# A change to a kernel

A Trainium2 kernel in raw Bass. Each change is traced through the code before it is run; then its result is given, and at the end why.

## The inputs

The reference program's inputs, by name, type and shape:

~~~text
x: float32 [4, 512, 512]
ctx_1024: float32 [4, 512, 256]
L0_attn_w_atten: float32 [1536, 512]
L0_attn_w_proj: float32 [512, 512]
L0_xattn_Wq: float32 [128, 256]
L0_xattn_bq: float32 [128]
L0_xattn_Wk: float32 [128, 256]
L0_xattn_bk: float32 [128]
L0_ffn_W_router: float32 [512, 8]
L0_ffn_We_gate: float32 [8, 512, 352]
L0_ffn_We_up: float32 [8, 512, 352]
L0_ffn_We_down: float32 [8, 352, 512]
L0_ffn_Ws_gate: float32 [512, 704]
L0_ffn_Ws_up: float32 [512, 704]
L0_ffn_Ws_down: float32 [704, 512]
~~~

## The kernel

This version passes the check below. Parts that the changes do not touch are left out, as marked.

~~~python
from contextlib import ExitStack
import numpy as np
import concourse.bass as bass
from concourse import mybir
P = 128
F32 = mybir.dt.float32
F32R = mybir.dt.float32r
I32 = mybir.dt.int32
ALU = mybir.AluOpType
ACT = mybir.ActivationFunctionType
AX_X = mybir.AxisListType.X
BATCHES, TOKENS, DIM = 4, 512, 512
CTX = 256
HEADS, HDIM = 16, 32
EXPERTS, EDIM = 8, 352
SHARED = 2
SLOTS = EXPERTS + SHARED
TT = TOKENS // P
TILES = BATCHES * TT
CC = DIM // P
GROUPS = HEADS * HDIM // P
GH = P // HDIM
STEPS = GROUPS * TT
BT = 256
BA = BT // P
BLOCKS = BATCHES * TOKENS // BT
ROUTED_BLOCKS = 2 * BLOCKS + EXPERTS - 1
SLOT_COLS = (ROUTED_BLOCKS + 1) * BA
GU_SIZE, D_SIZE = SLOTS * 2 * DIM * EDIM, SLOTS * EDIM * DIM
EXP_LAG, DIVIDE_LAG, TURN_LAG, WEIGH_LAG = 1, 2, 3, 4
HCHUNKS = [(f * P, min(P, EDIM - f * P)) for f in range((EDIM + P - 1) // P)]
NF = len(HCHUNKS)
EPS = 1e-5
SCALE = float(HDIM) ** -0.5
MASKED = -1e30
LOWEST = -3e38
def build(nc, x, ctxT, waT, wpT, wqT, wkT, bq, bk, wr, we, cosT, sinT, out):
    with ExitStack() as stack:
        def sb(name, shape, dt=F32):
            return stack.enter_context(nc.sbuf_tensor(name, shape, dt))
        def sem(name):
            return stack.enter_context(nc.semaphore(name))
# ... lines 43 to 48 left out
        xn3_d = nc.dram_tensor("xn3_d", [BATCHES * TOKENS, DIM], F32).ap()
        token_d = nc.dram_tensor("token_d", [SLOT_COLS * P, 1], I32).ap()
        y_d = nc.dram_tensor("y_d", [(ROUTED_BLOCKS + 1) * BT, DIM], F32).ap()
        attention = stack.enter_context(ExitStack())
        def sb(name, shape, dt=F32):
            return attention.enter_context(nc.sbuf_tensor(name, shape, dt))
# ... lines 55 to 101 left out
        def sb(name, shape, dt=F32):
            return stack.enter_context(nc.sbuf_tensor(name, shape, dt))
# ... lines 104 to 144 left out
        before = sb("before", [P, TILES + 1, EXPERTS])
# ... lines 146 to 157 left out
        ps = stack.enter_context(nc.psum_tensor("ps", [P, 8, 512], F32))
        S_BANK, T_BANK, O_BANK, QK_BANK, X_BANK = 0, 2, 4, 5, 6
        PROJ_BANKS = (S_BANK, S_BANK + 1, X_BANK, X_BANK + 1)
        NEXT_BANK = QK_BANK
        V_BANKS = (O_BANK, T_BANK, T_BANK + 1, O_BANK)
        XT_BANK, Y_BANK, COUNT_BANK = 3, 5, 7
        VALUES = {3 * t + at: (t, chunks) for t in range(TT) for at, chunks in enumerate(((0, 1), (2,), (3,)))}
        VALUE_COPIES = {3 * t + 3: t for t in range(TT)}
        QK_PLACES = {0: (0, (0, 1)), 1: (0, (2, 3)), 3: (1, (0, 1)), 4: (1, (2, 3))}
        ROPE_PLACES = {2: (0, (0,)), 4: (0, (1,)), 5: (1, (0,)), 7: (1, (1,))}
        CTX_QK = {1: 0, 2: 1}
        LN2_TURNS = {4: (0,), 5: (1,), 7: (2,), 8: (3,)}
        ENERGIES = {10: (0,), 11: (1,), 20: (2,), 21: (3,)}
        E_MAX, E_EXP, E_DIVIDE, E_TURN, E_COPY = 1, 2, 4, 5, 7
        MIXES = {28 + TT * t + c: (t, c) for t in range(TT) for c in range(TT)}
        MIX_ADDS = {28 + TT * t + TT: (t,) for t in range(TT)}
        LN2_SCALES = {0: 0, 1: 1, 2: 2, 3: 3}
        LN3_STATS = {33: 0, 37: 1, 41: 2, 45: 3}
        LN3_VARIANCE = 46
        LN3_SCALES = {48: 0, 49: 1, 50: 2, 51: 3}
        LN3_TURNS = {50: (0,), 51: (1,), 53: (2,), 54: (3,)}
        ROUTES = {56 + t: t for t in range(TT)}
        ROUTE, END_ROUTE = 64, 60
        CROSS_PLACES = END_ROUTE + 2
        NEXT_STATS = {22: (0, 1), 23: (2, 3)}
        NEXT_VARIANCE = 24
        NEXT_SCALES = {26: 0, 27: 1, 29: 2, 30: 3}
        NEXT_TURNS = {40: 0, 42: 1, 44: 2, 46: 3}
        NEXT_QK = 48
        PROJECTIONS = {64 + (GROUPS - 1) * t + g: (t, g) for t in range(TT) for g in range(GROUPS - 1)}
        SPLIT_PLACES = (56, 60, 64, 68, 72, 76)
        EARLY_BLOCKS, EARLY_PERIOD = 5, 7
        EARLY_GU = {1: 0, 2: 1, 3: 2}
        EARLY_TURN = 4
        EARLY_Y = {7: 0, 8: 1}
        EARLY_PLACES = (EARLY_BLOCKS - 1) * EARLY_PERIOD + 10
        COUNT_PLACE = CROSS_PLACES // 2
        def early(place, steps):
            for j in range(EARLY_BLOCKS):
                if place - j * EARLY_PERIOD in steps:
                    yield j, steps[place - j * EARLY_PERIOD]
        def later(steps, by):
            return {place + by: value for place, value in steps.items()}
        def second_ln(b):
            return b * 3 - 1
        def next_ln(b):
            return 1 if isinstance(b, int) and b == 0 else b * 3
        def third_ln(b, last):
            return b * 3 if last else b * 3 + 1
        def route_place(p):
            return END_ROUTE if isinstance(p, int) and p == BATCHES - 1 else ROUTE
        END_LN = 3 * BATCHES - 2
        def queries_keys(place, b, last, table):
            group, at = divmod(place, STEPS)
            if at in table and group + 1 < GROUPS:
                yield (b, group + 1) + table[at]
            if place - NEXT_QK in table and not last:
                yield (b + 1, 0) + table[place - NEXT_QK]
        x_loaded = sem("x_loaded")
        wa_loaded = sem("wa_loaded")
        tables_loaded = sem("tables_loaded")
        w_loaded = sem("w_loaded")
        ctx_loaded = sem("ctx_loaded")
# ... lines 221 to 286 left out
        def pass_wait(eng):
            eng.nop().then_inc(waited, 1)
        W_LOADS = 7
        STACK = 2 * 3 * GH * 16
        ROUTER_LINKS = 19
        ROPE_LINKS = 4
        def weight_chunks(gu, d):
            return ([gu[:, i:i + 2, :] for i in range(0, 2 * CC, 2)] +
                    [d[:, 0:NF - 1, :], d[0:HCHUNKS[-1][1], NF - 1, :]])
        WC = CC + 2
        RAW = 3 * 16
        def block_range(eng, e):
            lo = eng.value_load(first_i[0:1, bass.ds(e, 1)], min_val=0, max_val=ROUTED_BLOCKS - 1)
            hi = eng.value_load(first_i[0:1, bass.ds(e + 1, 1)], min_val=1, max_val=ROUTED_BLOCKS)
            return lo, hi
        x_v = x.rearrange("(b t p) d -> b p t d", p=P, t=TT)
        out_v = out.rearrange("(t p) d -> p t d", p=P)
        xn3_v = xn3_d.rearrange("(t p) d -> p t d", p=P)
        ctx_v = ctxT.rearrange("b (c p) n -> p (b c) n", p=P)
        NCTX = CTX // P
        block = stack.enter_context(nc.Block())
        @block.sync
        def _(sp):
            sp.dma_start(acc[:, 0:TT, :], x_v[0]).then_inc(x_loaded, 16)
            def load_context(p):
                sp.wait_ge(aT_done, p * TT)
                sp.dma_start(ctx_sb[:], ctx_v[:, bass.ds(p * NCTX, NCTX), :]).then_inc(ctx_loaded, 16)
            def stack_heads(b, g):
                for i, (stacks, parts) in enumerate(((qs, (rope_b, rope_b, rope_a)), (ks, (rope_b, rope_a, rope_b)))):
                    sp.wait_ge(rope_done, b * (2 * GROUPS) + (2 * g + i + 1))
                    for j, part in enumerate(parts):
                        for h in range(GH):
                            sp.dma_start(stacks[j * HDIM:(j + 1) * HDIM, g % 2, h, :].bitcast(F32),
                                         part[i][h * HDIM:(h + 1) * HDIM, :]).then_inc(stacked, 16)
            def store_xn3(p, ln):
                sp.wait_ge(ln_xn, ln * TT + TT)
                sp.dma_start(xn3_v[:, bass.ds(p * TT, TT), :], xn[:]).then_inc(xn3_stored, 16)
# ... lines 324 to 331 left out
            for loaded, moves in loads:
                if loaded is w_loaded:
                    stack_heads(0, 0)
                for dst, src in moves:
                    sp.dma_start(dst, src).then_inc(loaded, 16)
            gu_v = we[0:GU_SIZE].rearrange("(r p n) -> p r n", p=P, n=EDIM)
            d_v = we[GU_SIZE:GU_SIZE + D_SIZE].rearrange("(r n) -> r n", n=DIM)
            def load_weights(s):
                if not isinstance(s, int) or s:
                    sp.wait_ge(lo_made, s * WC)
                f0, fn = HCHUNKS[-1]
                sp.dma_start(gu_raw[:], gu_v[:, bass.ds(s * (2 * CC), 2 * CC), :]).then_inc(raw_loaded, 16)
                sp.dma_start(d_raw[:, 0:NF - 1, :], d_v[bass.ds(s * EDIM, (NF - 1) * P), :]
                             .rearrange("(f p) n -> p f n", p=P)).then_inc(raw_loaded, 16)
                sp.dma_start(d_raw[0:fn, NF - 1, :], d_v[bass.ds(s * EDIM + f0, fn), :]).then_inc(raw_loaded, 16)
            def beside(b, p, last=False):
                if p is not None:
                    load_context(p)
                for g in range(1, GROUPS):
                    stack_heads(b, g)
                if last:
                    load_weights(0)
                if p is not None:
                    store_xn3(p, third_ln(b, last))
                if not last:
                    stack_heads(b + 1, 0)
            beside(0, None)
            with sp.Fori(1, BATCHES - 1) as b:
                beside(b, b - 1)
            beside(BATCHES - 1, BATCHES - 2, last=True)
            def load_tokens(block):
                sp.dma_start(shared.x[:], xn3_v[:, bass.ds(block * BA, BA), :]).then_inc(shared.x_loaded, 16)
            load_context(BATCHES - 1)
            sp.wait_ge(yT_done, BATCHES * GROUPS)
            load_tokens(0)
            load_weights(1)
            for j in range(EARLY_BLOCKS):
                sp.wait_ge(shared.x_turned, j * BA + BA)
                load_tokens(j + 1)
            store_xn3(BATCHES - 1, END_LN + 1)
            sp.wait_ge(consts_b, 6)
            sp.dma_start(token_d.rearrange("(p n) o -> p (n o)", p=P), table_zero[:]).then_inc(table_cleared, 16)
# ... lines 374 to 379 left out
            def store_blocks(e):
                lo, hi = block_range(sp, e)
                with sp.Fori(lo, hi) as j:
                    sp.wait_ge(routed.y_out, j * BA + (BA + 2))
                    sp.dma_start(y_d[bass.ds(j * BT, BT), :].rearrange("(a p) d -> p a d", p=P), y_sb[:])\
                        .then_inc(y_stored, 16)
# ... lines 386 to 393 left out
            def store_out(j):
                sp.wait_ge(tile_done, j + 1)
                sp.dma_start(out_v[:, bass.ds(j * BA, BA), :], acc[:, bass.ds(j * BA, BA), :]).then_inc(stored, 16)
# ... lines 397 to 405 left out
        def _(pool):
# ... lines 407 to 417 left out
            def root(ln):
                pool.wait_ge(ln_var, ln + 1)
                nc.gpsimd.tensor_tensor(rstd[:], veps[:], power[:], ALU.pow).then_inc(ln_rstd, 1)
            def rotate(b, g):
                for i in range(2):
                    e = b * (2 * GROUPS) + (2 * g + i)
                    low, high = rope_a[i], rope_b[i]
                    pool.wait_ge(rope_link, e * ROPE_LINKS + 1)
                    nc.gpsimd.tensor_tensor(low[:], low[:], sin_sb[:], ALU.mult).then_inc(rope_sine, 1)
                    pool.wait_ge(rope_link, e * ROPE_LINKS + 4)
                    nc.gpsimd.tensor_tensor(low[:].bitcast(F32R), low[:], high[:], ALU.subtract).then_inc(rope_done, 1)
            def beside(b, last=False):
                if not isinstance(b, int) or b:
                    root(second_ln(b))
                rotate(b, 1)
                rotate(b, 2)
                if not last:
                    root(next_ln(b))
                rotate(b, 3)
                if not isinstance(b, int) or b:
                    root(third_ln(b, last))
                if not last:
                    rotate(b + 1, 0)
            root(0)
            pool.wait_ge(tables_loaded, 32)
            rotate(0, 0)
            beside(0)
            with pool.Fori(1, BATCHES - 1) as b:
                beside(b)
            beside(BATCHES - 1, last=True)
            root(BATCHES * 3 - 2)
            root(BATCHES * 3 - 1)
            pool.wait_ge(r_link, BATCHES * ROUTER_LINKS)
            pool.wait_ge(xn3_stored, 16 * BATCHES + 1)
            nc.gpsimd.memset(table_zero[:], 0).then_inc(consts_b, 1)
# ... lines 453 to 471 left out
            def gather(block):
                nc.gpsimd.tensor_copy(table_cur[:], table[:, bass.ds(block * BA, BA)]).then_inc(cur_copied, 1)
                pool.wait_ge(cur_copied, block + 1)
                pass_wait(pool)
                for a in range(BA):
                    pool.indirect_dma_start(out=routed.x[:, a, :], out_offset=None, in_=xn3_d,
                                            in_offset=bass.IndirectOffsetOnAxis(ap=table_cur[:, a:a + 1], axis=0))\
                        .then_inc(routed.x_loaded, 16)
# ... lines 480 to 502 left out
        def _(act):
            def copy_turned(dst, ln, tiles, banks=(X_BANK, X_BANK + 1)):
                for t in tiles:
                    act.wait_ge(ln_tr, ln * TT + t + 1)
                    nc.scalar.copy(dst[:, :, t * P:(t + 1) * P],
                                   ps[:, banks[t % 2], :].rearrange("p (c n) -> p c n", c=CC)).then_inc(ln_xnT, 1)
            def exponentials(b, n, h):
                w = (n % TT + 1) * P
                if h == 0:
                    act.wait_ge(nb_done, b * STEPS + n + 1)
                pr = probs[n % TT][:, h, 0:w]
                nc.scalar.activation(pr, pr, ACT.Exp, bias=nb[:, n % 2, h:h + 1], scale=SCALE,
                                     accum_out=sums[:, n % 2, h:h + 1]).then_inc(exp_done, 1)
            def copy_probsT(b, n, h):
                w = (n % TT + 1) * P
                if n >= 2 and h == 0:
                    act.wait_ge(pv_mm, b * STEPS + n - 1)
                act.wait_ge(pT_mm, b * HEADS * TT + GH * n + h + 1)
                nc.scalar.copy(probsT[n % 2][:, h, 0:w], ps[:, T_BANK + h % 2, 0:w]).then_inc(pT_done, 1)
            def copy_yT(b, n):
                if n % TT == TT - 1:
                    act.wait_ge(pv_mm, b * STEPS + n + 1)
                    nc.scalar.copy(yT[:, n // TT, :], ps[:, O_BANK, :]).then_inc(yT_done, 1)
            def cross(p, ln2, ln3, place):
                if place - 1 in CTX_QK:
                    i = CTX_QK[place - 1]
                    act.wait_ge(qk2_mm, p * 2 + i + 1)
                    nc.scalar.activation((q2, k2)[i][:], ps[:, X_BANK + i, :], ACT.Identity, bias=bias_sb[:, i:i + 1],
                                         scale=1.0).then_inc(qk2_done, 1)
                copy_turned(xn_xT, ln2, LN2_TURNS.get(place - 1, ()))
                for t in ENERGIES.get(place - E_EXP, ()):
                    act.wait_ge(e_nb, p * TT + t + 1)
                    nc.scalar.activation(att[:, t % 2, :], ps[:, X_BANK + t % 2, :], ACT.Exp, bias=a_nb[:, t:t + 1],
                                         scale=1.0, accum_out=a_sums[:, t:t + 1]).then_inc(e_exp, 1)
                for t in ENERGIES.get(place - E_COPY, ()):
                    act.wait_ge(aT_mm, p * TT + t + 1)
                    nc.scalar.copy(attT[:, :, t * P:(t + 1) * P],
                                   ps[:, X_BANK + t % 2, :].rearrange("p (c n) -> p c n", c=TT)).then_inc(aT_done, 1)
                copy_turned(xn_xT, ln3, LN3_TURNS.get(place - 1, ()))
                if place == route_place(p):
                    act.wait_ge(r_shift, p + 1)
                    nc.scalar.activation(r_sc[:], r_t[:], ACT.Exp).then_inc(r_exp, 1)
            def high_part(n, buf, i):
                src, dst = weight_chunks(gu_raw, d_raw)[i], weight_chunks(gu_hi[buf], d_hi[buf])[i]
                nc.scalar.copy(dst, src).then_inc(hi_made, 1)
            def copy_values(b, place):
                if place in VALUE_COPIES:
                    t = VALUE_COPIES[place]
                    act.wait_ge(v_mm, b * TT + t + 1)
                    nc.scalar.copy(v_sb[:, t, :], ps[:, V_BANKS[t], :]).then_inc(v_done, 1)
            def attend(b, p, last=False):
                if p is None:
                    for place in range(STEPS):
                        copy_values(b, place)
                for r in range(STEPS + WEIGH_LAG):
                    for h in range(GH):
# ... lines 559 to 562 left out
                        place = GH * r + h
                        if p is not None:
                            copy_values(b, place)
                        if p is not None:
                            cross(p, second_ln(b), third_ln(b, last), place)
                        if place - 1 in NEXT_TURNS and not last:
                            act.wait_ge(qk_mm, b * (2 * GROUPS) + 2 * GROUPS)
                            copy_turned(xnT, next_ln(b), (NEXT_TURNS[place - 1],), (NEXT_BANK, NEXT_BANK))
                        if place in SPLIT_PLACES and last:
                            if place == SPLIT_PLACES[0]:
                                act.wait_ge(raw_loaded, RAW)
                                act.wait_ge(stacked, BATCHES * GROUPS * STACK)
                            high_part(0, 0, SPLIT_PLACES.index(place))
                    if 0 <= r - WEIGH_LAG < STEPS:
# ... lines 577 to 583 left out
            def split(n, buf):
                act.wait_ge(slot_done, n - 1)
                act.wait_ge(raw_loaded, n * RAW + RAW)
                for i in range(WC):
                    high_part(n, buf, i)
            def turn(path, block):
                for a in range(BA):
                    act.wait_ge(path.x_turned, block * BA + a + 1)
                    nc.scalar.copy(path.xT_hi[:, :, a * P:(a + 1) * P],
                                   ps[:, XT_BANK + a, :].rearrange("p (c n) -> p c n", c=CC)).then_inc(path.xT_hi_done, 1)
            def silu_chunk(path, j, f):
                fn = HCHUNKS[f][1]
                act.wait_ge(path.gu_mm, j * NF + f + 1)
                nc.scalar.activation(sg[0:fn, f, :], ps[0:fn, f, 0:BT], ACT.Silu).then_inc(path.sg_done, 1)
            def hidden_high(path, j, f):
                fn = HCHUNKS[f][1]
                act.wait_ge(path.h_done, j * NF + NF + f + 1)
                nc.scalar.copy(h_hi[0:fn, f, :], hf[0:fn, f, :]).then_inc(path.h_hi_done, 1)
            def silu(path, j):
                for f in range(NF + 1):
                    if f < NF:
                        silu_chunk(path, j, f)
                    if f >= 1:
                        hidden_high(path, j, f - 1)
                turn(path, j + 1)
            turn(shared, 0)
            for place in range(EARLY_PLACES):
                for half in range(2):
                    cross(BATCHES - 1, END_LN, END_LN + 1, 2 * place + half)
                for j, f in early(place, later(EARLY_GU, 1)):
                    silu_chunk(shared, j, f)
                for j, f in early(place, later(EARLY_GU, 2)):
                    hidden_high(shared, j, f)
                for j, _ in early(place, {EARLY_TURN + 1: 0}):
                    turn(shared, j + 1)
            for j in range(EARLY_BLOCKS, EARLY_BLOCKS + 2):
                silu(shared, j)
            act.wait_ge(raw_loaded, 2 * RAW)
            for i in range(WC):
                high_part(1, 1, i)
            with act.Fori(EARLY_BLOCKS + 2, BLOCKS) as j:
# ... lines 625 to 636 left out
        def _(pe):
            pe.wait_ge(consts, 3)
            def turn_tile(ln, t, src, bank):
                for c in range(CC):
                    last = nc.tensor.transpose(ps[:, bank, c * P:(c + 1) * P], src[:, t, c * P:(c + 1) * P], ident[:])
                last.then_inc(ln_tr, 1)
            def turn_ln(ln, tiles, src, free):
                for t in tiles:
                    pe.wait_ge(ln_xn, ln * TT + t + 1)
                    if t < 2:
                        pe.wait_ge(free[t][0], free[t][1])
                    else:
                        pe.wait_ge(ln_xnT, ln * TT + t - 1)
                    turn_tile(ln, t, src, X_BANK + t % 2)
            def turn_next(b, t):
                ln = next_ln(b)
                pe.wait_ge(ln_xn, ln * TT + t + 1)
                if t == 0:
                    pe.wait_ge(qk_used, b * (2 * GROUPS) + 2 * GROUPS)
                else:
                    pe.wait_ge(ln_xnT, ln * TT + t)
                turn_tile(ln, t, xn1, NEXT_BANK)
            def project_qk(b, g, i, chunks):
                e = 2 * g + i
                if chunks[0] == 0 and (not isinstance(b, int) or b or e):
                    pe.wait_ge(qk_used, b * (2 * GROUPS) + e)
                for c in chunks:
                    col = i * DIM + g * P
                    last = nc.tensor.matmul(ps[:, QK_BANK, :], wa_sb[:, c, col:col + P], xnT[:, c, :],
                                            start=(c == 0), stop=(c == CC - 1))
                if CC - 1 in chunks:
                    last.then_inc(qk_mm, 1)
            def scores(b, n, h):
                g, i = divmod(n, TT)
                w = max((i + 1) * P, 2 * P)
                if h == 0:
                    pe.wait_ge(stacked, b * (GROUPS * STACK) + (g + 1) * STACK)
                if n or h >= 2:
                    pe.wait_ge(s_masked, b * HEADS * TT + GH * n + h - 1)
                nc.tensor.matmul(ps[:, S_BANK + h % 2, 0:w], qs[:, g % 2, h, i * P:(i + 1) * P],
                                 ks[:, g % 2, h, 0:w],
                                 start=True, stop=True).then_inc(s_mm, 1)
            def turn_probs(b, n, h):
                pe.wait_ge(p_ready, b * HEADS * TT + GH * n + h + 1)
                if n or h >= 2:
                    pe.wait_ge(pT_done, b * HEADS * TT + GH * n + h - 1)
                for j in range(n % TT + 1):
                    last = nc.tensor.transpose(ps[:, T_BANK + h % 2, j * P:(j + 1) * P],
                                               probs[n % TT][:, h, j * P:(j + 1) * P], ident[:])
                last.then_inc(pT_mm, 1)
            def weigh(b, n, j):
                g, i = divmod(n, TT)
                if j == 0:
                    pe.wait_ge(pT_done, b * HEADS * TT + GH * n + GH)
                    if i == 0 and g >= 1:
                        pe.wait_ge(yT_done, b * GROUPS + g)
                for h in range(GH):
                    last = nc.tensor.matmul(ps[h * HDIM:(h + 1) * HDIM, O_BANK, i * P:(i + 1) * P],
# ... lines 695 to 699 left out
            def project_out(b, t, g):
                out_mm = nc.tensor.matmul(ps[:, PROJ_BANKS[t], :], yT[:, g, t * P:(t + 1) * P], wp_sb[:, g, :],
                                          start=(g == 0), stop=(g == GROUPS - 1))
                if g == GROUPS - 1:
                    out_mm.then_inc(proj_mm, 1)
            def project_last(p):
                pe.wait_ge(yT_done, p * GROUPS + GROUPS)
                for t in range(TT):
                    project_out(p, t, GROUPS - 1)
            def cross(p, ln2, ln3, place):
                if place in CTX_QK:
                    i = CTX_QK[place]
                    w = (wq_sb, wk_sb)[i]
                    pe.wait_ge(ctx_loaded, p * 16 + 16)
                    pe.wait_ge(proj_added, p * TT + TT)
                    for c in range(NCTX):
                        last = nc.tensor.matmul(ps[:, X_BANK + i, :], w[:, c, :], ctx_sb[:, c, :],
                                                start=(c == 0), stop=(c == NCTX - 1))
                    last.then_inc(qk2_mm, 1)
                turn_ln(ln2, LN2_TURNS.get(place, ()), xn, [(qk2_done, p * 2 + 1), (qk2_done, p * 2 + 2)])
                for t in ENERGIES.get(place, ()):
                    if t < 2:
                        pe.wait_ge(ln_xnT, ln2 * TT + TT)
                    else:
                        pe.wait_ge(aT_done, p * TT + t - 1)
                    nc.tensor.matmul(ps[:, X_BANK + t % 2, :], q2[:, t * P:(t + 1) * P], k2[:], start=True, stop=True)\
                        .then_inc(e_mm, 1)
                for t in ENERGIES.get(place - E_TURN, ()):
                    pe.wait_ge(a_ready, p * TT + t + 1)
                    for c in range(TT):
                        last = nc.tensor.transpose(ps[:, X_BANK + t % 2, c * P:(c + 1) * P],
                                                   att[:, t % 2, c * P:(c + 1) * P], ident[:])
                    last.then_inc(aT_mm, 1)
                if place in MIXES:
                    t, c = MIXES[place]
                    if c == 0 and t < 2:
                        pe.wait_ge(aT_done, p * TT + TT)
                    elif c == 0:
                        pe.wait_ge(xm_added, p * TT + t - 1)
                    mix = nc.tensor.matmul(ps[:, X_BANK + t % 2, :], xn_xT[:, c, t * P:(t + 1) * P], attT[:, c, :],
                                           start=(c == 0), stop=(c == TT - 1))
                    if c == TT - 1:
                        mix.then_inc(xm_mm, 1)
                turn_ln(ln3, LN3_TURNS.get(place, ()), xn, [(xm_added, p * TT + TT - 1), (xm_added, p * TT + TT)])
                if place in ROUTES:
                    t = ROUTES[place]
                    pe.wait_ge(ln_xnT, ln3 * TT + TT)
                    for c in range(CC):
                        last = nc.tensor.matmul(ps[:, X_BANK, t * EXPERTS:(t + 1) * EXPERTS],
                                                xn_xT[:, c, t * P:(t + 1) * P], wr_sb[:, c, :],
                                                start=(c == 0), stop=(c == CC - 1))
                    if t == TT - 1:
                        last.then_inc(r_mm, 1)
            def values(b, place):
                if place in VALUES:
                    t, chunks = VALUES[place]
                    if place == 3 * (TT - 1):
                        pe.wait_ge(v_done, b * TT + 1)
                    for c in chunks:
                        v = nc.tensor.matmul(ps[:, V_BANKS[t], :], xnT[:, c, t * P:(t + 1) * P],
                                             wa_sb[:, c, 2 * DIM:3 * DIM], start=(c == 0), stop=(c == CC - 1))
                    if CC - 1 in chunks:
                        v.then_inc(v_mm, 1)
            def attend(b, p, last=False):
# ... lines 764 to 770 left out
                for r in range(STEPS + WEIGH_LAG):
# ... lines 772 to 777 left out
                    for h in range(GH):
                        if r < STEPS:
                            scores(b, r, h)
                        if 0 <= r - WEIGH_LAG < STEPS and h <= (r - WEIGH_LAG) % TT:
                            weigh(b, r - WEIGH_LAG, h)
                        if 0 <= r - TURN_LAG < STEPS:
                            turn_probs(b, r - TURN_LAG, h)
                        place = GH * r + h
                        if p is not None:
                            values(b, place)
                        if place in PROJECTIONS:
                            t, g = PROJECTIONS[place]
                            if g == 0 and t == 0:
                                if p is None:
                                    pe.wait_ge(w_loaded, 16 * W_LOADS)
                                pe.wait_ge(s_masked, b * (HEADS * TT) + HEADS * TT)
                                pe.wait_ge(yT_done, b * GROUPS + (GROUPS - 1))
                            if g == 0 and t == 2 and p is not None:
                                pe.wait_ge(r_shift, p + 1)
                                pe.wait_ge(ln_xnT, third_ln(b, last) * TT + TT)
                            project_out(b, t, g)
                        if place == NEXT_QK and not last:
                            pe.wait_ge(ln_xnT, next_ln(b) * TT + TT)
                        for what in queries_keys(place, b, last, QK_PLACES):
                            project_qk(*what)
                        if p is not None:
                            cross(p, second_ln(b), third_ln(b, last), place)
                        if place in NEXT_TURNS and not last:
                            turn_next(b, NEXT_TURNS[place])
            turn_ln(0, range(TT), xn1, [(consts, 3), (consts, 3)])
# ... lines 808 to 817 left out
            def turn(path, block):
                pe.wait_ge(path.x_loaded, block * (16 * path.loads) + 16 * path.loads)
                for a in range(BA):
                    for c in range(CC):
                        last = nc.tensor.transpose(ps[:, XT_BANK + a, c * P:(c + 1) * P], path.x[:, a, c * P:(c + 1) * P],
                                                   ident[:])
                    last.then_inc(path.x_turned, 1)
            def gate_up(path, j, buf, f):
                f0, fn = HCHUNKS[f]
                pe.wait_ge(path.h_done, j * NF + f + 1)
                for m in range(2):
                    terms = [(w, xT, m * CC + c, c) for w, xT in ((gu_hi[buf], path.xT_hi), (gu_lo[buf], path.xT_hi),
                                                                  (gu_hi[buf], path.xT_lo)) for c in range(CC)]
                    for i, (w, xT, r, c) in enumerate(terms):
                        last = nc.tensor.matmul(ps[0:fn, f, m * BT:(m + 1) * BT], w[:, r, f0:f0 + fn], xT[:, c, :],
                                                start=(i == 0), stop=(i == len(terms) - 1))
                last.then_inc(path.gu_mm, 1)
            def down(buf, f, a, bank):
                fn = HCHUNKS[f][1]
                for i, (h, w) in enumerate(((h_hi, d_hi[buf]), (h_hi, d_lo[buf]), (h_lo, d_hi[buf]))):
                    last = nc.tensor.matmul(ps[:, bank, :], h[0:fn, f, a * P:(a + 1) * P], w[0:fn, f, :],
                                            start=(f == 0 and i == 0), stop=(f == NF - 1 and i == 2),
                                            skip_group_check=True)
                return last
            def expert(path, j, buf):
                pe.wait_ge(path.xT_done, j * BA + BA)
                for f in range(NF):
                    gate_up(path, j, buf, f)
                turn(path, j + 1)
                pe.wait_ge(path.y_out, j * BA + BA)
                for f in range(NF):
                    pe.wait_ge(path.hT_done, j * NF + f + 1)
                    for a in range(BA):
                        last = down(buf, f, a, Y_BANK + a)
                        if f == NF - 1:
                            last.then_inc(path.y_mm, 1)
            turn(shared, 0)
            for place in range(EARLY_PLACES):
                for half in range(2):
                    cross(BATCHES - 1, END_LN, END_LN + 1, 2 * place + half)
                if place == COUNT_PLACE:
                    pe.wait_ge(consts_b, 6)
                    pe.wait_ge(both_done, 1)
                    flat = both[:].rearrange("p t e -> p (t e)")
                    nc.tensor.matmul(ps[:, COUNT_BANK, 0:P], tri[:], flat, start=True, stop=True)
                    nc.tensor.matmul(ps[:, COUNT_BANK, P:2 * P], ones[:], flat, start=True, stop=True)\
                        .then_inc(count_mm, 1)
                for j, f in early(place, EARLY_GU):
                    if f == 0:
                        pe.wait_ge(lo_made, WC)
                        pe.wait_ge(shared.xT_done, j * BA + BA)
                    gate_up(shared, j, 0, f)
# ... lines 870 to 898 left out
        def _(dve):
# ... lines 900 to 902 left out
            def tile_stats(b, ln, t):
                nc.vector.bn_stats(stats[:, t, :], acc[:, bass.ds(b * TT + t, 1), :]
                                   .rearrange("p o d -> p (o d)")).then_inc(ln_stats, 1)
            def variances(ln):
                per = 2 * TT
                dve.wait_ge(ln_stats, ln * per + TT)
                pass_wait(dve)
                for t in range(TT):
                    nc.vector.bn_aggr(mv[:, t, :], stats[:, t, :]).then_inc(ln_stats, 1)
                dve.wait_ge(ln_stats, ln * per + per)
                nc.vector.tensor_scalar(veps[:], mv[:, :, 1], EPS, None, ALU.add).then_inc(ln_var, 1)
            def scale(dst, b, ln, t):
                if t == 0:
                    if not isinstance(ln, int) or ln:
                        dve.wait_ge(ln_tr, ln * TT)
                    dve.wait_ge(ln_rstd, ln + 1)
                nc.vector.tensor_scalar(dst[:, t, :], acc[:, bass.ds(b * TT + t, 1), :]
                                        .rearrange("p o d -> p (o d)"), mv[:, t, 0:1], rstd[:, t:t + 1],
                                        ALU.subtract, ALU.mult).then_inc(ln_xn, 1)
            swap = [i ^ 1 for i in range(32)]
            def rope(b, g, i, steps):
                e = 2 * g + i
                links = b * (2 * GROUPS * ROPE_LINKS) + e * ROPE_LINKS
                raw, low, high = ps[:, QK_BANK, :], rope_a[i], rope_b[i]
                if 0 in steps:
                    if not isinstance(b, int) or b or g:
                        dve.wait_ge(stacked, b * (GROUPS * STACK) + g * STACK)
                    dve.wait_ge(qk_mm, b * (2 * GROUPS) + e + 1)
                    pass_wait(dve)
                    nc.vector.stream_shuffle(low[:], raw, swap).then_inc(rope_link, 1)
# ... lines 933 to 935 left out
                if 1 in steps:
                    dve.wait_ge(rope_sine, b * (2 * GROUPS) + (e + 1))
                    nc.vector.tensor_tensor(low[:], low[:], high[:], ALU.add).then_inc(rope_link, 1)
                    dve.wait_ge(rope_link, links + 3)
# ... lines 940 to 953 left out
            def divide(b, n, h):
                w = (n % TT + 1) * P
                if h == 0:
                    dve.wait_ge(exp_done, b * HEADS * TT + GH * n + GH)
                    nc.vector.reciprocal(rsum[:, n % 2, :], sums[:, n % 2, :]).then_inc(rsum_done, 1)
                    dve.wait_ge(rsum_done, b * STEPS + n + 1)
                pr = probs[n % TT][:, h, 0:w]
                nc.vector.tensor_scalar(pr, pr, rsum[:, n % 2, h:h + 1], None, ALU.mult).then_inc(p_ready, 1)
            def add_to_residual(b, t, bank, ready, added):
                dve.wait_ge(ready, b * TT + t + 1)
                tile = acc[:, bass.ds(b * TT + t, 1), :].rearrange("p o d -> p (o d)")
                nc.vector.tensor_tensor(tile, tile, ps[:, bank, :], ALU.add).then_inc(added, 1)
            def after_projection(p, ln):
                for t in range(TT):
                    add_to_residual(p, t, PROJ_BANKS[t], proj_mm, proj_added)
                    dve.wait_ge(proj_added, p * TT + t + 1)
                    pass_wait(dve)
                    tile_stats(p, ln, t)
                variances(ln)
            def route(b):
                count = [0]
                def link(ins):
                    count[0] += 1
                    ins.then_inc(r_link, 1)
                    dve.wait_ge(r_link, b * ROUTER_LINKS + count[0])
                def wide(m):
                    return m.unsqueeze(2).to_broadcast([P, TT, EXPERTS])
                logits = ps[:, X_BANK, 0:TT * EXPERTS].rearrange("p (t e) -> p t e", e=EXPERTS)
                dve.wait_ge(r_mm, b + 1)
                link(nc.vector.tensor_reduce(r_m[:], logits, AX_X, ALU.max))
                nc.vector.tensor_tensor(r_t[:], logits, wide(r_m[:]), ALU.subtract).then_inc(r_shift, 1)
                dve.wait_ge(r_exp, b + 1)
                link(nc.vector.tensor_reduce(r_m[:], r_sc[:], AX_X, ALU.add))
                link(nc.vector.reciprocal(r_m[:], r_m[:]))
                link(nc.vector.tensor_tensor(r_sc[:], r_sc[:], wide(r_m[:]), ALU.mult))
                def pick(k, values, scratch):
                    tiles = bass.ds(b * TT, TT)
                    link(nc.vector.tensor_reduce(r_m[:], values, AX_X, ALU.max))
                    link(nc.vector.tensor_copy(weight[:, k, tiles], r_m[:]))
                    link(nc.vector.tensor_tensor(scratch, values, wide(r_m[:]), ALU.is_lt))
                    link(nc.vector.scalar_tensor_tensor(out=scratch, in0=scratch, scalar=float(EXPERTS),
                                                        in1=iota8[:], op0=ALU.mult, op1=ALU.add))
                    link(nc.vector.tensor_reduce(r_m[:], scratch, AX_X, ALU.min))
                    link(nc.vector.tensor_tensor(r_oh[:], iota8[:], wide(r_m[:]), ALU.is_equal))
                    link(nc.vector.tensor_copy(onehot[:, k, tiles, :], r_oh[:]))
                pick(0, r_sc[:], r_t[:])
                link(nc.vector.scalar_tensor_tensor(out=r_t[:], in0=r_oh[:], scalar=-2.0, in1=r_sc[:],
                                                    op0=ALU.mult, op1=ALU.add))
                pick(1, r_t[:], r_t[:])
                assert count[0] == ROUTER_LINKS, count
            def cross(p, ln2, ln3, place):
                if place in LN2_SCALES:
                    if LN2_SCALES[place] == 0:
                        dve.wait_ge(xn3_stored, p * 16 + 1)
                    scale(xn, p, ln2, LN2_SCALES[place])
                for t in ENERGIES.get(place - E_MAX, ()):
                    dve.wait_ge(e_mm, p * TT + t + 1)
                    nc.vector.tensor_reduce(a_mx[:, t:t + 1], ps[:, X_BANK + t % 2, :], AX_X, ALU.max)\
                        .then_inc(e_max, 1)
                    dve.wait_ge(e_max, p * TT + t + 1)
                    nc.vector.tensor_scalar(a_nb[:, t:t + 1], a_mx[:, t:t + 1], -1.0, None, ALU.mult)\
                        .then_inc(e_nb, 1)
                for t in ENERGIES.get(place - E_DIVIDE, ()):
                    dve.wait_ge(e_exp, p * TT + t + 1)
                    nc.vector.reciprocal(a_rsum[:, t:t + 1], a_sums[:, t:t + 1]).then_inc(e_rsum, 1)
                    dve.wait_ge(e_rsum, p * TT + t + 1)
                    nc.vector.tensor_scalar(att[:, t % 2, :], att[:, t % 2, :], a_rsum[:, t:t + 1], None,
                                            ALU.mult).then_inc(a_ready, 1)
                for t in MIX_ADDS.get(place, ()):
                    add_to_residual(p, t, X_BANK + t % 2, xm_mm, xm_added)
                if place in LN3_STATS:
                    dve.wait_ge(xm_added, p * TT + LN3_STATS[place] + 1)
                    pass_wait(dve)
                    tile_stats(p, ln3, LN3_STATS[place])
                if place == LN3_VARIANCE:
                    variances(ln3)
                if place in LN3_SCALES:
                    scale(xn, p, ln3, LN3_SCALES[place])
                if place == route_place(p):
                    route(p)
            def low_part(n, buf, i):
                dve.wait_ge(hi_made, n * WC + (i + 1))
                src, high, dst = (weight_chunks(gu, d)[i] for gu, d in
                                  ((gu_raw, d_raw), (gu_hi[buf], d_hi[buf]), (gu_lo[buf], d_lo[buf])))
                nc.vector.tensor_tensor(dst, src, high.bitcast(F32), ALU.subtract).then_inc(lo_made, 1)
            def attend(b, p, last=False):
                if p is not None:
                    after_projection(p, second_ln(b))
                for r in range(STEPS + WEIGH_LAG):
                    for h in range(GH):
                        if 0 <= r - DIVIDE_LAG < STEPS:
# ... lines 1045 to 1048 left out
                        for what in queries_keys(place, b, last, ROPE_PLACES):
                            rope(*what)
                        if p is not None:
                            cross(p, second_ln(b), third_ln(b, last), place)
                        if not last:
                            for t in NEXT_STATS.get(place, ()):
                                if t == 0 and p is None:
                                    dve.wait_ge(w_loaded, 16 * W_LOADS)
                                    pass_wait(dve)
# ... lines 1058 to 1060 left out
                            if place in NEXT_SCALES:
                                scale(xn1, b + 1, next_ln(b), NEXT_SCALES[place])
                        if place in SPLIT_PLACES and last:
                            low_part(0, 0, SPLIT_PLACES.index(place))
            for t in range(TT):
# ... lines 1066 to 1081 left out
            dve.nop().then_inc(y_stored, 16)
            after_projection(BATCHES - 1, END_LN)
            count = [0]
            def link(ins):
                count[0] += 1
                ins.then_inc(d_link, 1)
                dve.wait_ge(d_link, count[0])
            within = ps[:, COUNT_BANK, 0:P].rearrange("p (t e) -> p t e", e=EXPERTS)
            def count_tokens():
                dve.wait_ge(xn3_stored, 16 * BATCHES + 1)
                nc.vector.tensor_tensor(both[:], onehot[:, 0], onehot[:, 1], ALU.add).then_inc(both_done, 1)
                link(nc.vector.memset(before[:, 0, :], 0.0))
                link(nc.vector.memset(first[:, 0:1], 0.0))
                dve.wait_ge(count_mm, 1)
                dve.wait_ge(consts_b, 6)
                link(nc.vector.tensor_copy(tots[:], ps[:, COUNT_BANK, P:2 * P].rearrange("p (t e) -> p t e", e=EXPERTS)))
                for t in range(TILES):
                    link(nc.vector.tensor_tensor(before[:, t + 1, :], before[:, t, :], tots[:, t, :], ALU.add))
# ... lines 1100 to 1120 left out
            def turn(path, block):
                for a in range(BA):
                    dve.wait_ge(path.xT_hi_done, block * BA + a + 1)
                    cols = slice(a * P, (a + 1) * P)
                    nc.vector.tensor_tensor(path.xT_lo[:, :, cols], ps[:, XT_BANK + a, :].rearrange("p (c n) -> p c n", c=CC),
                                            path.xT_hi[:, :, cols].bitcast(F32), ALU.subtract).then_inc(path.xT_done, 1)
            def gate_by_up(path, j, f):
                fn = HCHUNKS[f][1]
                dve.wait_ge(path.sg_done, j * NF + f + 1)
                nc.vector.tensor_tensor(hf[0:fn, f, :], sg[0:fn, f, :], ps[0:fn, f, BT:2 * BT], ALU.mult)\
                    .then_inc(path.h_done, 1)
            def hidden_low(path, j, f):
                fn = HCHUNKS[f][1]
                dve.wait_ge(path.h_hi_done, j * NF + f + 1)
                nc.vector.tensor_tensor(h_lo[0:fn, f, :], hf[0:fn, f, :], h_hi[0:fn, f, :].bitcast(F32),
                                        ALU.subtract).then_inc(path.hT_done, 1)
            def expert(path, j, put):
                for f in range(NF + 1):
                    if f < NF:
                        gate_by_up(path, j, f)
                    if f >= 1:
                        hidden_low(path, j, f - 1)
                turn(path, j + 1)
                for a in range(BA):
                    dve.wait_ge(path.y_mm, j * BA + a + 1)
                    put(a)
            def tile_of(j, a):
                return acc[:, bass.ds(j * BA + a, 1), :].rearrange("p o d -> p (o d)")
            def adder(j, bank):
                def add(a):
                    tile = tile_of(j, a)
                    nc.vector.tensor_tensor(tile, tile, ps[:, bank(a), :], ALU.add).then_inc(shared.y_out, 1)
                return add
            turn(shared, 0)
            for place in range(EARLY_PLACES):
                for j, a in early(place, later(EARLY_Y, 1)):
                    dve.wait_ge(shared.y_mm, j * BA + a + 1)
                    adder(j, lambda a: Y_BANK)(a)
                for half in range(2):
                    cross(BATCHES - 1, END_LN, END_LN + 1, 2 * place + half)
                for j, f in early(place, later(EARLY_GU, 1)):
                    gate_by_up(shared, j, f)
                for j, f in early(place, later(EARLY_GU, 2)):
                    hidden_low(shared, j, f)
                for j, _ in early(place, {EARLY_TURN + 1: 0}):
                    turn(shared, j + 1)
                if place == COUNT_PLACE:
                    count_tokens()
                    place_experts()
            j = EARLY_BLOCKS
            expert(shared, j, adder(j, lambda a: Y_BANK + a))
            expert(shared, j + 1, adder(j + 1, lambda a: Y_BANK + a))
# ... lines 1173 to 1184 left out
                        def store(a):
                            if a == 0:
                                dve.wait_ge(y_stored, j * 16 + 16)
                            nc.vector.tensor_copy(y_sb[:, a, :], ps[:, Y_BANK + a, :]).then_inc(routed.y_out, 1)
# ... lines 1189 to 1192 left out
                def add(a):
                    tile = tile_of(j, a)
                    nc.vector.tensor_tensor(tile, tile, ps[:, Y_BANK + a, :], ALU.add).then_inc(shared.y_out, 1)
# ... lines 1196 to 1209 left out
def rope_tables():
    theta = (1.0 / np.float32(10000.0) ** (np.arange(0, HDIM, 2, dtype=np.float32) / np.float32(HDIM))).astype(np.float32)
    angle = np.outer(np.arange(TOKENS, dtype=np.float32), theta).astype(np.float32)
    by_feature = np.repeat(np.arange(HDIM // 2), 2)
    sign = np.tile(np.array([-1.0, 1.0], np.float32), HDIM // 2)
    cos = np.cos(angle)[:, by_feature].T
    sin = (np.sin(angle)[:, by_feature] * sign).T
    return (np.ascontiguousarray(np.tile(cos, (GH, 1)), np.float32),
            np.ascontiguousarray(np.tile(sin, (GH, 1)), np.float32))
def kernel(**inputs):
# ... lines 1220 to 1240 left out
    args = [nc.dram_tensor(k, v.shape, mybir.dt.from_np(v.dtype), kind="ExternalInput").ap() for k, v in arrays.items()]
    out = nc.dram_tensor("out", (BATCHES * TOKENS, DIM), F32, kind="ExternalOutput").ap()
# ... lines 1243 to 1246 left out
~~~

## The check

Each version is built for the chip and then run in the instruction-level simulator with its race detector on. The run must end, and the outputs must be finite and agree with the reference within bounds. A version can fail by a data race, a semaphore race, a deadlock, NaN or inf, wrong values, a read of memory that it has not written, or a refusal by the build. The simulator fills memory that was never written with NaN and refuses most reads of bytes that still belong to an earlier tile.

## Change 1, to the kernel above

~~~diff
--- before.py
+++ after.py
@@ -169,29 +169,32 @@
         LN2_TURNS = {4: (0,), 5: (1,), 7: (2,), 8: (3,)}
         ENERGIES = {10: (0,), 11: (1,), 20: (2,), 21: (3,)}
         E_MAX, E_EXP, E_DIVIDE, E_TURN, E_COPY = 1, 2, 4, 5, 7
-        MIXES = {28 + TT * t + c: (t, c) for t in range(TT) for c in range(TT)}
-        MIX_ADDS = {28 + TT * t + TT: (t,) for t in range(TT)}
+        MIXES = {38 + TT * t + c: (t, c) for t in range(TT) for c in range(TT)}
+        MIX_ADDS = {38 + TT * t + TT: (t,) for t in range(TT)}
         LN2_SCALES = {0: 0, 1: 1, 2: 2, 3: 3}
-        LN3_STATS = {33: 0, 37: 1, 41: 2, 45: 3}
-        LN3_VARIANCE = 46
-        LN3_SCALES = {48: 0, 49: 1, 50: 2, 51: 3}
-        LN3_TURNS = {50: (0,), 51: (1,), 53: (2,), 54: (3,)}
-        ROUTES = {56 + t: t for t in range(TT)}
-        ROUTE, END_ROUTE = 64, 60
-        CROSS_PLACES = END_ROUTE + 2
+        LN3_STATS = {43: 0, 47: 1, 51: 2, 55: 3}
+        LN3_VARIANCE = 56
+        LN3_SCALES = {58: 0, 59: 1, 60: 2, 61: 3}
+        LN3_TURNS = {60: (0,), 61: (1,), 63: (2,), 64: (3,)}
+        ROUTES = {66 + t: t for t in range(TT)}
+        ROUTE = 70
+        CROSS_PLACES = ROUTE + 2
+        NO_CROSS = range(30, 38)
         NEXT_STATS = {22: (0, 1), 23: (2, 3)}
         NEXT_VARIANCE = 24
         NEXT_SCALES = {26: 0, 27: 1, 29: 2, 30: 3}
         NEXT_TURNS = {40: 0, 42: 1, 44: 2, 46: 3}
         NEXT_QK = 48
-        PROJECTIONS = {64 + (GROUPS - 1) * t + g: (t, g) for t in range(TT) for g in range(GROUPS - 1)}
+        PROJECTIONS = {67 + (GROUPS - 1) * t + g: (t, g) for t in range(TT) for g in range(GROUPS - 1)}
         SPLIT_PLACES = (56, 60, 64, 68, 72, 76)
         EARLY_BLOCKS, EARLY_PERIOD = 5, 7
         EARLY_GU = {1: 0, 2: 1, 3: 2}
         EARLY_TURN = 4
         EARLY_Y = {7: 0, 8: 1}
         EARLY_PLACES = (EARLY_BLOCKS - 1) * EARLY_PERIOD + 10
-        COUNT_PLACE = CROSS_PLACES // 2
+        COUNT_PLACE = (CROSS_PLACES - len(NO_CROSS)) // 2
+        def cross_places(place):
+            return [at for at in range(CROSS_PLACES + 1) if at not in NO_CROSS][2 * place:2 * place + 2]
         def early(place, steps):
             for j in range(EARLY_BLOCKS):
                 if place - j * EARLY_PERIOD in steps:
@@ -204,8 +207,6 @@
             return 1 if isinstance(b, int) and b == 0 else b * 3
         def third_ln(b, last):
             return b * 3 if last else b * 3 + 1
-        def route_place(p):
-            return END_ROUTE if isinstance(p, int) and p == BATCHES - 1 else ROUTE
         END_LN = 3 * BATCHES - 2
         def queries_keys(place, b, last, table):
             group, at = divmod(place, STEPS)
@@ -351,10 +352,10 @@
                     stack_heads(b, g)
                 if last:
                     load_weights(0)
+                if not last:
+                    stack_heads(b + 1, 0)
                 if p is not None:
                     store_xn3(p, third_ln(b, last))
-                if not last:
-                    stack_heads(b + 1, 0)
             beside(0, None)
             with sp.Fori(1, BATCHES - 1) as b:
                 beside(b, b - 1)
@@ -434,10 +435,10 @@
                 if not last:
                     root(next_ln(b))
                 rotate(b, 3)
+                if not last:
+                    rotate(b + 1, 0)
                 if not isinstance(b, int) or b:
                     root(third_ln(b, last))
-                if not last:
-                    rotate(b + 1, 0)
             root(0)
             pool.wait_ge(tables_loaded, 32)
             rotate(0, 0)
@@ -539,7 +540,7 @@
                     nc.scalar.copy(attT[:, :, t * P:(t + 1) * P],
                                    ps[:, X_BANK + t % 2, :].rearrange("p (c n) -> p c n", c=TT)).then_inc(aT_done, 1)
                 copy_turned(xn_xT, ln3, LN3_TURNS.get(place - 1, ()))
-                if place == route_place(p):
+                if place == ROUTE:
                     act.wait_ge(r_shift, p + 1)
                     nc.scalar.activation(r_sc[:], r_t[:], ACT.Exp).then_inc(r_exp, 1)
             def high_part(n, buf, i):
@@ -608,8 +609,8 @@
                 turn(path, j + 1)
             turn(shared, 0)
             for place in range(EARLY_PLACES):
-                for half in range(2):
-                    cross(BATCHES - 1, END_LN, END_LN + 1, 2 * place + half)
+                for at in cross_places(place):
+                    cross(BATCHES - 1, END_LN, END_LN + 1, at)
                 for j, f in early(place, later(EARLY_GU, 1)):
                     silu_chunk(shared, j, f)
                 for j, f in early(place, later(EARLY_GU, 2)):
@@ -853,8 +854,8 @@
                             last.then_inc(path.y_mm, 1)
             turn(shared, 0)
             for place in range(EARLY_PLACES):
-                for half in range(2):
-                    cross(BATCHES - 1, END_LN, END_LN + 1, 2 * place + half)
+                for at in cross_places(place):
+                    cross(BATCHES - 1, END_LN, END_LN + 1, at)
                 if place == COUNT_PLACE:
                     pe.wait_ge(consts_b, 6)
                     pe.wait_ge(both_done, 1)
@@ -1029,7 +1030,7 @@
                     variances(ln3)
                 if place in LN3_SCALES:
                     scale(xn, p, ln3, LN3_SCALES[place])
-                if place == route_place(p):
+                if place == ROUTE:
                     route(p)
             def low_part(n, buf, i):
                 dve.wait_ge(hi_made, n * WC + (i + 1))
@@ -1156,8 +1157,8 @@
                 for j, a in early(place, later(EARLY_Y, 1)):
                     dve.wait_ge(shared.y_mm, j * BA + a + 1)
                     adder(j, lambda a: Y_BANK)(a)
-                for half in range(2):
-                    cross(BATCHES - 1, END_LN, END_LN + 1, 2 * place + half)
+                for at in cross_places(place):
+                    cross(BATCHES - 1, END_LN, END_LN + 1, at)
                 for j, f in early(place, later(EARLY_GU, 1)):
                     gate_by_up(shared, j, f)
                 for j, f in early(place, later(EARLY_GU, 2)):
~~~

### Trace

1. Hunks in order.
- Tables: `MIXES` 38..53, `MIX_ADDS` 42/46/50/54, `LN3_STATS` 43..55, variance 56, scales 58..61, turns 60/61/63/64, `ROUTES` 66..69, `ROUTE = 70`, `PROJECTIONS` 67..78, `COUNT_PLACE`, and new `NO_CROSS` and `cross_places`. Banks 0, 1, 6, 7; `xn`, `xn_xT`, `attT`.
- `route_place` removed.
- SP `beside`: `stack_heads(b + 1, 0)` before `store_xn3`; `stacked`, `xn3_stored`.
- Pool `beside`: `rotate(b + 1, 0)` before `root(third_ln)`; `rope_sine`, `rope_done`, `ln_rstd`.
- ACT and DVE: route at `ROUTE`.
- ACT, PE, DVE early loops: `for at in cross_places(place)`.

2. Range of the tables. `STEPS` = 16 and `WEIGH_LAG` = 4 give 20 rounds, places 0..79. The last projection is 67+3*3+2 = 78, so all 12 are issued before `project_last`. The route at 70 and every LN3 entry are also inside. Closed.

3. Could the early loop drop a cross step? `cross_places` lists 0..29 and 38..72, which is 65 entries. PE uses in the gap: energies 10, 11, 20, 21, turns 14, 15, 24, 25, mixes from 38. ACT copies at 17, 18, 27, 28. DVE divides at 14, 15, 24, 25; `MIX_ADDS` starts at 42. Nothing falls on 30..37. `EARLY_PLACES` = 4*7+10 = 38, so slices reach index 75, beyond 64. The last slice holding anything is place 32, with `at` = 72. No step is lost or repeated.

4. Mixes. At 38 PE waits `aT_done` p*4+4; ACT makes the last copy at 28. t=2 starts at 46 and waits `xm_added` p*4+1, incremented by DVE at 42. t=3 starts at 50 and waits +2, from DVE at 46. Bank 6 holds t=0 then t=2, so the wait covers the read. DVE stats follow the adds by one place with a wait on `xm_added` +t+1; 55 precedes the variance at 56.

5. Does the interleaving with the next batch's projections form a cycle? PE at 40 waits `qk_used` b*8+8. That needs the group 3 ropes, DVE places 32+2..32+7 = 34..39; DVE has no mix add before 42, so it can reach them. PE at 49 issues the first `project_qk` of b+1; DVE rope step 0 is at 50. PE at 51 starts i=1 after `qk_used` from DVE 50; DVE takes i=1 at 53. Meanwhile PE's mixes at 46 and 50 need only DVE 42 and 46. Each wait points to an earlier place.

6. Pool order. DVE ropes for (b+1, 0) are at 50, 52, 53, 55; `variances(ln3)` is at 56. Step 1 waits `rope_sine`, which Pool gives in `rotate`. With `root(third_ln)` first, Pool would wait for 56 while DVE at 52 waited for Pool; the new order puts `rotate(b + 1, 0)` first. Its last wait, `rope_link` e*4+4, is met by DVE at 55. Pool then waits `ln_var`, and DVE at 58 waits `ln_rstd`. For b=0 the third root is absent. For the last batch the order is root(8), rotations 1..3, root(9); no rope follows group 3. Closed.

7. SP order. `stack_heads(b + 1, 0)` waits `rope_done`, reachable after place 55; `store_xn3` waits `ln_xn` third*4+4, reached at 61. In the old order SP would wait for the LN first, harmless but late. Does the stack write overrun `qs[:, 0]` while group 2 is being read? Group 2 scores are PE places 32..47, and `rope_done` descends from `qk_mm` issued after them; the Trainium skill's TensorE page says MATMULs start and complete in program order. The write is ordered. The rope buffers: rope step 0 of (b+1, 0) waits `stacked` (b+1)*4*STACK, all groups of b. `xn` is next written by `scale` after `dve.wait_ge(xn3_stored, p * 16 + 1)`, so the later store is still covered.

8. Cumulative LN counters. For b=1 the order is ln 2 (turns 4..8), ln 3 (40..46), ln 4 (60..64). `scale` at 58 waits `ln_tr` 16, meaning all of ln 3's turns at 46. ACT copies ln 4 at 61, 62, 64, 65. PE t=2 at 63 waits the copy of t=0 (ACT 61); t=3 at 64 waits ACT 62. Turns at 60 and 61 wait `xm_added` +3 and +4. ACT's write into `xn_xT` follows `ln_tr`, issued by PE after mix 53, so the old contents are no longer read.

9. Bank 6 at the end of a batch. `ROUTES` at 66 waits `ln_xnT` third*4+4 (ACT 65). `r_mm` comes at 69. DVE at 70 reduces, then subtracts and increments `r_shift`. Projections t=0 and t=1, at 67..72, use banks 0 and 1; scores ended at 63 and PE waits for all of `s_masked`. Could t=2 overwrite the logits? It starts at 73 in bank 6 behind `pe.wait_ge(r_shift, p + 1)`; the first reduction was linked before the subtraction, so both reads are done. Bank 7 for t=3 was last read by ACT's copy, covered by `ln_xnT`. ACT's exponential at 70 needs only that `r_shift`.

10. Last batch with the split. DVE low parts at 56..76 wait for ACT high parts of the same place, and ACT's cross waits at or before that place need DVE steps no later than it. ACT at 70 waits DVE 70, whose predecessor is low part 68, already met by ACT 68. SP issues `load_weights(0)` before `store_xn3`, so `raw_loaded` does not depend on the moved LN. The overlay of buffers is set in lines left out; the split already ran beside cross work, with ROUTE formerly at 64.

11. Early phase. Place 70 is index 62, early place 31; `COUNT_PLACE` = (72-8)//2 = 32. `ROUTES` are indices 58..61, places 29 and 30. At 32 PE stops on `both_done`. DVE must first do `gate_by_up` (j=4, f=2) and `hidden_low` (j=4, f=1). Their `gate_up` was issued by PE at 31 and 30, and ACT does not need PE's place 32. Then `count_tokens` waits `xn3_stored` 65. The scales are indices 50..53, places 25 and 26. SP needs `x_turned` 10 beforehand, from PE's turn of block 4 at place 21+4 = 25. Available.

12. `consts_b` 6 depends on Pool, which waits `r_link` 76 and `xn3_stored` 65. The first comes after DVE's route at 31, the second from SP; neither needs PE 32. Bank 7: the last turn is at 64, index 56, place 28, and PE waits its copy through `ln_xnT` at `ROUTES` in place 29. The count matmuls are safe. Place 32 on PE then turns block 5, loaded after `x_turned` 10. `place_experts` is partly left out; DVE enters it with route complete, one place after its former slot.

13. Token loads. Blocks 4 and 5 read batch 2. DVE waits `xn3_stored` 49 at early place 0; block 4 is loaded only after block 3's turn at PE place 18, downstream of DVE's LN2 work. Store before load holds.

14. No fault found. The tightest new access is projection t=2 at 73 overwriting the router logits of 70, closed by the `r_shift` wait; next is Pool's rotation finishing at 55 before the variance at 56. Left-out lines hold the remaining risk. The forecast is a pass.

Verdict before the run: it passes the check (chance of passing: 88 in 100).

### Result

The version passed the check.

## Why change 1 passed

A near version deadlocked:

~~~text
DeadlockException: Deadlock detected!
simulate(): machine quiescent with 29 timeline(s) still parked — deadlock:
  core 0 I-2280: parked on SemWait { wait: SyncWait { sync_type: semaphore, id: 104, ant_name: Some("shared_gu_mm"), wait_mode: sem_ge_imm, wait_value: Some(7), wait_reg: None }, receive_overhead_ns: 8 }
  core 0 I-452: parked on SemWait { wait: SyncWait { sync_type: semaphore, id: 101, ant_name: Some("shared_x_turned"), wait_mode: sem_ge_imm, wait_value: Some(8), wait_reg: None }, receive_overhead_ns: 0 }
[cut]
~~~

From that version to this one:

~~~diff
--- before.py
+++ after.py
@@ -180,5 +180,5 @@
         ROUTE = 70
         CROSS_PLACES = ROUTE + 2
-        NO_CROSS = range(28, 38)
+        NO_CROSS = range(30, 38)
         NEXT_STATS = {22: (0, 1), 23: (2, 3)}
         NEXT_VARIANCE = 24
~~~

The easiest place to break is the skip list for the last batch's cross work. `cross_places` drops every place in `NO_CROSS` on PE, ACT and DVE, so no dropped place may hold a step.

The latest user before the gap is ACT's copy. `ENERGIES` has key 21 for t = 3, and with `E_COPY` = 7 that copy runs at 28. It gives the last `aT_done`, and PE's first mix at 38 waits `pe.wait_ge(aT_done, p * TT + TT)`, which is 16 for p = 3. `NO_CROSS = range(30, 38)` keeps 28, and the mixes start at 38.

The near version's `range(28, 38)` drops it. `aT_done` then stops at 15. Place 38 becomes index 28, early place 14, where PE would stop. The message fits: ACT's likely wait for `shared_gu_mm` 7 is chunk 0 of block 2, which PE issues at early place 15. SP's wait for `shared_x_turned` 8 needs block 3's turn, likely at 18 (that PE line is left out). The printed part does not show PE's own parked wait, so that link comes from the code.

The deciding rule is the code's: every increment a later wait counts on must still be issued.

On a chip. No chip run of this version is shown, and a pass in the simulator leaves that open.

The trace in hindsight. Step 3 decided it: it lists the ACT copies at "17, 18, 27, 28" and finds 30..37 empty; step 4 ties the copy at 28 to PE's wait at 38.
Step 3 is false in "turns 14, 15, 24, 25": with `E_TURN` = 5 PE turns at 15, 16, 25 and 26, still outside the gap. Step 5 is false in "PE at 49 issues the first `project_qk` of b+1": `QK_PLACES` has key 0, so the first is at 48, and 49 finishes it.
Steps 5 and 6 rest partly on left-out rope lines, step 10 on an unseen buffer overlay, and steps 11 and 12 on the unseen PE turn and `place_experts`. The pass settles these doubts for the simulator.

To carry over. When a schedule table is replayed with a range of places skipped, list every engine's steps with their lags (`E_MAX` to `E_COPY`) and check that no skipped place holds an increment a later wait counts on.
